# A change to a kernel

A Trainium2 kernel in Tile. Each change is traced through the code before it is run; then its result is given, and at the end why.

## The kernel

This version passes the check below.

~~~python
import math
from contextlib import ExitStack
import concourse.bass as bass
import concourse.tile as tile
from concourse import mybir
from concourse.masks import make_identity
from concourse._compat import with_exitstack
F16 = mybir.dt.float16
F32 = mybir.dt.float32
AF = mybir.ActivationFunctionType
ALU = mybir.AluOpType
AX = mybir.AxisListType
PSUM = bass.MemoryType.PSUM
DRAM = bass.MemoryType.DRAM
P = 128
XS = 16.0
WS = 256.0
KS = 64.0
QS = 16.0
PS = 4096.0
VS = 64.0
@with_exitstack
def tile_decoder(ctx: ExitStack, tc: tile.TileContext, x, cx, Wq1, bq1, Wk1, bk1, Wv1, bv1,
                 Wq, Wk, Wv, Wo, qnw, knw, rw, rb, eb, out):
    nc = tc.nc
    B, S, E = x.shape
    L = cx.shape[1]
    D1, H1 = Wq1.shape[1:]
    G1 = Wk1.shape[2]
    J1 = H1 // G1
    NC = E // P
    KVH = Wk.shape[1] // P
    G = Wq.shape[1] // Wk.shape[1]
    NQ = S // P
    NF = L // P
    REM = L - NF * P
    NT = NF + NQ + 1
    NPAIR = (NT + 1) // 2
    TL = NF // 2
    NEX = rw.shape[0]
    assert NF % 2 == 0 and NQ == 2 and 0 < REM < P and NC == 4 and G == 4 and NT == 15
    M1 = D1 * G1
    const = ctx.enter_context(tc.tile_pool(name="const", bufs=1))
    p1 = ctx.enter_context(tc.tile_pool(name="p1", bufs=1))
    p2 = ctx.enter_context(tc.tile_pool(name="p2", bufs=2))
    pst = ctx.enter_context(tc.tile_pool(name="pst", bufs=3))
    pkv = ctx.enter_context(tc.tile_pool(name="pkv", bufs=4))
    pS = ctx.enter_context(tc.tile_pool(name="pS", bufs=8))
    pP = ctx.enter_context(tc.tile_pool(name="pP", bufs=5))
    dr = ctx.enter_context(tc.tile_pool(name="dr", bufs=1, space=DRAM))
    q_ps = ctx.enter_context(tc.tile_pool(name="q_ps", bufs=2, space=PSUM))
    v_ps = ctx.enter_context(tc.tile_pool(name="v_ps", bufs=2, space=PSUM))
    k_ps = ctx.enter_context(tc.tile_pool(name="k_ps", bufs=1, space=PSUM))
    m_ps = ctx.enter_context(tc.tile_pool(name="m_ps", bufs=1, space=PSUM))
    t_ps = ctx.enter_context(tc.tile_pool(name="t_ps", bufs=2, space=PSUM))
    def tps(name):
        return t_ps.tile([P, 512], F32, tag="t", name=name)
    def split(dst_h, dst_l, src, scale):
        nc.scalar.activation(dst_h, src, AF.Copy, scale=scale)
        nc.vector.scalar_tensor_tensor(dst_l, src, scale, dst_h, ALU.mult, ALU.subtract)
    ident = const.tile([P, P], F32, name="ident")
    make_identity(nc, ident)
    lnps = const.tile([P, 1], F32, name="lnps")
    nc.gpsimd.memset(lnps, math.log(PS))
    mhalf = const.tile([P, 8], F32, name="mhalf")
    nc.gpsimd.memset(mhalf, -0.5)
    kw = const.tile([P, 2], F32, name="kw")
    nc.sync.dma_start(out=kw[:, 0:1], in_=qnw.rearrange("(p o) -> p o", o=1))
    nc.sync.dma_start(out=kw[:, 1:2], in_=knw.rearrange("(p o) -> p o", o=1))
    kwc = const.tile([P, 1], F32, name="kwc")
    nc.vector.scalar_tensor_tensor(kwc, kw[:, 0:1], KS / math.sqrt(P), kw[:, 1:2], ALU.mult, ALU.mult)
    y = [[const.tile([P, E], F32, name=f"y_{b}_{i}") for i in range(NQ)] for b in range(B)]
    W1 = const.tile([P, 2, NC, 3 * M1], F16, name="W1")
    b1 = const.tile([P, 3 * M1], F32, name="b1")
    def prep1():
        bqt = p2.tile([P, D1 * H1], F32, tag="xt", name="bqt")
        nc.sync.dma_start(out=bqt, in_=bq1.rearrange("(o d) h -> o (d h)", o=1).broadcast_to([P, D1 * H1]))
        nc.vector.tensor_reduce(b1[:, 0:M1], bqt.rearrange("p (m j) -> p m j", j=J1), AX.X, ALU.add)
        nc.sync.dma_start(out=b1[:, M1:2 * M1], in_=bk1.rearrange("(o d) h -> o (d h)", o=1).broadcast_to([P, M1]))
        nc.sync.dma_start(out=b1[:, 2 * M1:], in_=bv1.rearrange("(o d) h -> o (d h)", o=1).broadcast_to([P, M1]))
        for c in range(NC):
            wq = pst.tile([P, D1 * H1], F32, tag="st", name=f"w1q_{c}")
            nc.sync.dma_start(out=wq, in_=Wq1[c * P:(c + 1) * P].rearrange("c d h -> c (d h)"))
            wf = p2.tile([P, 3 * M1], F32, tag="w1f", name=f"w1f_{c}", bufs=1)
            nc.sync.dma_start(out=wf[:, M1:2 * M1], in_=Wk1[c * P:(c + 1) * P].rearrange("c d h -> c (d h)"))
            nc.sync.dma_start(out=wf[:, 2 * M1:], in_=Wv1[c * P:(c + 1) * P].rearrange("c d h -> c (d h)"))
            nc.vector.tensor_reduce(wf[:, 0:M1], wq.rearrange("p (m j) -> p m j", j=J1), AX.X, ALU.add)
            split(W1[:, 0, c, :], W1[:, 1, c, :], wf, WS)
    def layernorm(dst, src, name):
        st = p2.tile([P, 6], F32, tag="bnst", name=f"bnst_{name}")
        nc.vector.bn_stats(st, src)
        mv = p2.tile([P, 2], F32, tag="bnmv", name=f"bnmv_{name}")
        nc.vector.bn_aggr(mv, st)
        nc.vector.tensor_scalar(mv[:, 1:2], mv[:, 1:2], 1e-5, None, ALU.add)
        rs = p2.tile([P, 1], F32, tag="bnrs", name=f"bnrs_{name}")
        nc.gpsimd.tensor_tensor(rs, mv[:, 1:2], mhalf[:, 0:1], ALU.pow)
        nc.vector.tensor_scalar(dst, src, mv[:, 0:1], rs, ALU.subtract, ALU.mult)
    def stage1(b, i):
        n = f"{b}_{i}"
        xt = p2.tile([P, E], F32, tag="xt", name=f"xt_{n}")
        nc.sync.dma_start(out=xt, in_=x[b, i * P:(i + 1) * P, :])
        yield
        tp = tps(f"x1tp_{n}")
        for c in range(NC):
            nc.tensor.transpose(tp[:, c * P:(c + 1) * P], xt[:, c * P:(c + 1) * P], ident)
        xT = p1.tile([P, 2, NC * P], F16, tag="xT", name=f"xT_{n}")
        split(xT[:, 0, :], xT[:, 1, :], tp, XS)
        ps = k_ps.tile([P, 512], F32, tag="k", name=f"p1_{n}")
        mm3(ps[:, :3 * M1], [(xT[:, 0, c * P:(c + 1) * P], xT[:, 1, c * P:(c + 1) * P],
                              W1[:, 0, c, :], W1[:, 1, c, :]) for c in range(NC)])
        qkv = p1.tile([P, 3, M1], F32, tag="qkv", name=f"qkv_{n}")
        nc.vector.scalar_tensor_tensor(qkv.rearrange("p a m -> p (a m)"), ps[:, :3 * M1], 1.0 / (XS * WS), b1,
                                       ALU.mult, ALU.add)
        yield
        qv = qkv[:, 0, :].rearrange("p (d g) -> p d g", g=G1)
        kv = qkv[:, 1, :].rearrange("p (d g) -> p d g", g=G1)
        vv = qkv[:, 2, :].rearrange("p (e g) -> p g e", g=G1)
        DH = D1 // 2
        sc = p1.tile([P, D1, D1], F32, tag="sc", name=f"sc_{n}")
        mx = p1.tile([P, 3, D1], F32, tag="mx1", name=f"mx_{n}")
        ot = p1.tile([P, D1, G1], F32, tag="ot", name=f"ot_{n}")
        for k in range(2):
            dd = slice(k * DH, (k + 1) * DH)
            pr = pS.tile([P, DH, D1, G1], F32, tag="S", name=f"pr_{n}_{k}")
            sh = [P, DH, D1, G1]
            nc.vector.tensor_tensor(pr, qv[:, dd].unsqueeze(2).broadcast_to(sh), kv.unsqueeze(1).broadcast_to(sh), ALU.mult)
            nc.vector.tensor_reduce(sc[:, dd], pr, AX.X, ALU.add)
            yield
        nc.vector.tensor_reduce(mx[:, 0, :], sc, AX.X, ALU.max)
        nc.vector.tensor_tensor(sc, sc, mx[:, 0, :].unsqueeze(2).broadcast_to([P, D1, D1]), ALU.subtract)
        nc.scalar.activation(sc, sc, AF.Exp, scale=1.0 / math.sqrt(D1))
        nc.vector.tensor_reduce(mx[:, 1, :], sc, AX.X, ALU.add)
        nc.vector.reciprocal(mx[:, 2, :], mx[:, 1, :])
        for k in range(2):
            dd = slice(k * DH, (k + 1) * DH)
            pr = pS.tile([P, DH, G1, D1], F32, tag="S", name=f"pr2_{n}_{k}")
            sh = [P, DH, G1, D1]
            nc.gpsimd.tensor_tensor(pr, sc[:, dd].unsqueeze(2).broadcast_to(sh), vv.unsqueeze(1).broadcast_to(sh), ALU.mult)
            nc.vector.tensor_reduce(ot[:, dd], pr, AX.X, ALU.add)
            yield
        nc.vector.tensor_tensor(ot, ot, mx[:, 2, :].unsqueeze(2).broadcast_to([P, D1, G1]), ALU.mult)
        nc.vector.tensor_tensor(xt.rearrange("p (m j) -> p m j", j=J1), xt.rearrange("p (m j) -> p m j", j=J1),
                                ot.rearrange("p d g -> p (d g)").unsqueeze(2).broadcast_to([P, M1, J1]), ALU.add)
        layernorm(y[b][i], xt, f"1_{n}")
        yield
    def mm3(dst, quads, start=True, stop=True, skip=False):
        n = len(quads)
        for k, (ah, al, bh, bl) in enumerate(quads):
            nc.tensor.matmul(dst, ah, bh, start=start and k == 0, stop=False, skip_group_check=skip)
            nc.tensor.matmul(dst, ah, bl, start=False, stop=False, skip_group_check=skip)
            nc.tensor.matmul(dst, al, bh, start=False, stop=stop and k == n - 1, skip_group_check=skip)
    Wt = {}
    def wprep_kv(h):
        w = p2.tile([P, 2, NC, 2 * P], F16, tag="wkv", name=f"wkv_{h}")
        Wt["kv", h] = w
        s = pst.tile([P, NC, 2 * P], F32, tag="st", name=f"st_kv_{h}")
        nc.sync.dma_start(out=s[:, :, 0:P], in_=Wk[:, h * P:(h + 1) * P].rearrange("(c p) d -> p c d", p=P))
        nc.sync.dma_start(out=s[:, :, P:], in_=Wv[:, h * P:(h + 1) * P].rearrange("(c p) d -> p c d", p=P))
        split(w[:, 0], w[:, 1], s, WS)
    def wprep_q(h):
        w = p1.tile([P, 2, NC, G * P], F16, tag="wq", name=f"wq_{h}")
        Wt["q", h] = w
        for a in range(0, NC, 2):
            s = pst.tile([P, 2, G * P], F32, tag="st", name=f"st_q_{h}_{a}")
            nc.sync.dma_start(out=s, in_=Wq[a * P:(a + 2) * P, h * G * P:(h + 1) * G * P].rearrange("(c p) d -> p c d", p=P))
            split(w[:, 0, a:a + 2], w[:, 1, a:a + 2], s, WS)
    def wprep_o(h):
        w = p1.tile([P, 2, G, E], F16, tag="wo", name=f"wo_{h}")
        Wt["o", h] = w
        for a in range(0, G, 2):
            s = pst.tile([P, 2, E], F32, tag="st", name=f"st_o_{h}_{a}")
            r0 = (h * G + a) * P
            nc.sync.dma_start(out=s, in_=Wo[r0:r0 + 2 * P, :].rearrange("(c p) d -> p c d", p=P))
            split(w[:, 0, a:a + 2], w[:, 1, a:a + 2], s, WS)
    kvd = [[dr.tile([P, 2 * 2 * NC * P], F16, name=f"kvd_{b}_{p}") for p in range(NPAIR)] for b in range(B)]
    kvt = {}
    RW = 2 * NC * REM
    def nk(t):
        return REM if t == NT - 1 else P
    def kview(tile_, t):
        if t == NT - 1:
            return tile_[:, :RW].rearrange("p (l c k) -> p l c k", l=2, c=NC)
        o = (t % 2) * 2 * NC * P
        return tile_[:, o:o + 2 * NC * P].rearrange("p (l c k) -> p l c k", l=2, c=NC)
    def tiles_of(p):
        return [t for t in (2 * p, 2 * p + 1) if t < NT]
    src = {}
    def kv_load(u, p):
        h, b = divmod(u, B)
        kt = pkv.tile([P, 2 * 2 * NC * P], F16, tag="kv", name=f"kv_{u}_{p}")
        kvt[u, p] = kt
        w = RW if p == NPAIR - 1 else 2 * 2 * NC * P
        if h > 0:
            nc.sync.dma_start(out=kt[:, :w], in_=kvd[b][p][:, :w])
            return
        if p == TL:
            return
        s = pst.tile([P, 2, E], F32, tag="st", name=f"cst_{b}_{p}")
        src[b, p] = s
        if p == NPAIR - 1:
            nc.sync.dma_start(out=s[:REM, 0, :], in_=cx[b, NF * P:, :])
        else:
            nc.sync.dma_start(out=s, in_=cx[b, 2 * p * P:(2 * p + 2) * P, :].rearrange("(t p) e -> p t e", p=P))
    def kv_make(u, p):
        h, b = divmod(u, B)
        if h > 0:
            return
        kt = kvt[u, p]
        for t in tiles_of(p):
            k = nk(t)
            tp = tps(f"kvtp_{b}_{t}")
            for c in range(NC):
                sc = y[b][t - NF][:, c * P:(c + 1) * P] if p == TL else src[b, p][:k, t % 2, c * P:(c + 1) * P]
                nc.tensor.transpose(tp[:, c * k:(c + 1) * k], sc, ident[:k, :k])
            v = kview(kt, t)
            split(v[:, 0], v[:, 1], tp[:, :NC * k].rearrange("p (c k) -> p c k", c=NC), XS)
        w = RW if p == NPAIR - 1 else 2 * 2 * NC * P
        if KVH > 1:
            nc.sync.dma_start(out=kvd[b][p][:, :w], in_=kt[:, :w])
    KT, VT, QT = {}, {}, {}
    PW = XS * WS
    def proj_new(u):
        KT[u] = p2.tile([P, 2, NT * P], F16, tag="KT", name=f"KT_{u}")
        VT[u] = (p2.tile([P, NT, P + 1], F16, tag="Vh", name=f"Vh_{u}"),
                 p2.tile([P, NT, P], F16, tag="Vl", name=f"Vl_{u}"))
        QT[u] = p2.tile([P, 2, G, S], F16, tag="QT", name=f"QT_{u}")
        nc.gpsimd.memset(KT[u][:, :, (NT - 1) * P + REM:], 0.0)
        nc.gpsimd.memset(VT[u][0][:, :, P:], 1.0)
    def kv_proj(u, p):
        h, b = divmod(u, B)
        wkv = Wt["kv", h]
        ts_ = tiles_of(p)
        n = len(ts_)
        k = nk(ts_[0])
        ps = k_ps.tile([P, 2, 2 * P], F32, tag="k", name=f"kvp_{u}_{p}")
        for j, t in enumerate(ts_):
            v = kview(kvt[u, p], t)
            mm3(ps[:k, j, :], [(v[:, 0, c], v[:, 1, c], wkv[:, 0, c], wkv[:, 1, c]) for c in range(NC)])
        ss = p2.tile([P, 2], F32, tag="kss", name=f"kss_{u}_{p}")
        kn = p2.tile([P, 2, P], F32, tag="kn", name=f"kn_{u}_{p}")
        for j in range(n):
            nc.scalar.activation(kn[:k, j, :], ps[:k, j, 0:P], AF.Square, accum_out=ss[:k, j:j + 1])
        rk = p2.tile([P, 2], F32, tag="krk", name=f"krk_{u}_{p}")
        nc.gpsimd.tensor_scalar(ss[:k, :n], ss[:k, :n], 1.0 / P, 1e-6 * PW * PW, ALU.mult, ALU.add)
        nc.gpsimd.tensor_tensor(rk[:k, :n], ss[:k, :n], mhalf[:k, :n], ALU.pow)
        vh, vl = VT[u]
        t0 = ts_[0]
        nc.scalar.activation(vh[:k, t0:t0 + n, 0:P], ps[:k, :n, P:], AF.Copy, scale=VS / PW)
        nc.vector.scalar_tensor_tensor(vl[:k, t0:t0 + n, :], ps[:k, :n, P:], VS / PW, vh[:k, t0:t0 + n, 0:P],
                                       ALU.mult, ALU.subtract)
        nc.vector.tensor_tensor(kn[:k, :n, :], ps[:k, :n, 0:P], rk[:k, :n].unsqueeze(2).broadcast_to([k, n, P]), ALU.mult)
        tp = tps(f"ktp_{u}_{p}")
        for j in range(n):
            nc.tensor.transpose(tp[:, j * k:(j + 1) * k], kn[:k, j, :], ident[:k, :k])
        d = KT[u][:, :, t0 * P:t0 * P + n * k]
        nc.scalar.activation(d[:, 0], tp[:, :n * k], AF.Copy, scale=kwc)
        nc.vector.scalar_tensor_tensor(d[:, 1], tp[:, :n * k], kwc, d[:, 0], ALU.mult, ALU.subtract)
    def q_proj(u, i):
        h, b = divmod(u, B)
        wq = Wt["q", h]
        ps = k_ps.tile([P, G, P], F32, tag="k", name=f"qp_{u}_{i}")
        v = kview(kvt[u, TL], NF + i)
        mm3(ps.rearrange("p g d -> p (g d)"), [(v[:, 0, c], v[:, 1, c], wq[:, 0, c], wq[:, 1, c]) for c in range(NC)])
        ss = p2.tile([P, G], F32, tag="qss", name=f"qss_{u}_{i}")
        qn = p2.tile([P, G, P], F32, tag="qn", name=f"qn_{u}_{i}")
        for g in range(G):
            nc.scalar.activation(qn[:, g, :], ps[:, g, :], AF.Square, accum_out=ss[:, g:g + 1])
        rq = p2.tile([P, G], F32, tag="qrq", name=f"qrq_{u}_{i}")
        nc.gpsimd.tensor_scalar(ss, ss, 1.0 / (P * QS * QS), 1e-6 * PW * PW / (QS * QS), ALU.mult, ALU.add)
        nc.gpsimd.tensor_tensor(rq, ss, mhalf[:, :G], ALU.pow)
        nc.vector.tensor_tensor(qn, ps, rq.unsqueeze(2).broadcast_to([P, G, P]), ALU.mult)
        tp = tps(f"qtp_{u}_{i}")
        for g in range(G):
            nc.tensor.transpose(tp[:, g * P:(g + 1) * P], qn[:, g, :], ident)
        d = QT[u][:, :, :, i * P:(i + 1) * P]
        tv = tp.rearrange("p (g d) -> p g d", g=G)
        nc.scalar.copy(d[:, 0], tv)
        nc.vector.tensor_tensor(d[:, 1], tv, d[:, 0], ALU.subtract)
    CH = 4
    NCH = (NT + CH - 1) // CH
    Sc, Pc, Mx, Mb, Acc, OT = {}, {}, {}, {}, {}, {}
    ES = 1.0 / (KS * QS)
    def qk(n, p):
        u, g = divmod(n, G)
        ts_ = tiles_of(p)
        m = len(ts_)
        ps = q_ps.tile([P, 2, S], F32, tag="q", name=f"s_{n}_{p}")
        kt, qt = KT[u], QT[u]
        for j, t in enumerate(ts_):
            a = kt[:, :, t * P:(t + 1) * P]
            mm3(ps[:, j, :], [(a[:, 0], a[:, 1], qt[:, 0, g], qt[:, 1, g])])
        c, o = divmod(2 * p, CH)
        if o == 0:
            Sc[n, c] = pS.tile([P, CH, S], F32, tag="S", name=f"S_{n}_{c}")
        sv = Sc[n, c][:, o:o + m, :]
        nc.scalar.copy(sv, ps[:, :m, :])
        if p == 0:
            Mx[n] = p2.tile([P, 2, S], F32, tag="M", name=f"M_{n}")
        elif p == 1:
            nc.vector.tensor_tensor(Mx[n], ps, Sc[n, 0][:, 0:2, :], ALU.max)
        elif m == 2:
            nc.vector.tensor_tensor(Mx[n], ps, Mx[n], ALU.max)
        else:
            k = nk(NT - 1)
            nc.vector.tensor_tensor(Mx[n][:k, 0, :], ps[:k, 0, :], Mx[n][:k, 0, :], ALU.max)
    def qmax(n):
        M = Mx.pop(n)
        nc.vector.tensor_tensor(M[:, 0, :], M[:, 0, :], M[:, 1, :], ALU.max)
        mp = m_ps.tile([P, 2, S], F32, tag="m", name=f"mp_{n}")
        for i in range(NQ):
            nc.tensor.transpose(mp[:, 0, i * P:(i + 1) * P], M[:, 0, i * P:(i + 1) * P], ident)
        m = p2.tile([P, NQ], F32, tag="mq", name=f"mq_{n}")
        nc.vector.tensor_reduce(m, mp[:, 0, :].rearrange("p (i k) -> p i k", i=NQ), AX.X, ALU.max)
        for i in range(NQ):
            nc.tensor.transpose(mp[:, 1, i * P:(i + 1) * P], m[:, i:i + 1].broadcast_to([P, P]), ident)
        Mb[n] = mp
    def soft(n, c):
        s = Sc.pop((n, c))
        m = min(CH, NT - c * CH)
        sv = s[:, :m, :]
        nc.vector.tensor_tensor(sv, sv, Mb[n][:, 1, :].unsqueeze(1).broadcast_to([P, m, S]), ALU.subtract)
        pt = pP.tile([P, 2, CH, S], F16, tag="P", name=f"P_{n}_{c}")
        Pc[n, c] = pt
        nc.scalar.activation(pt[:, 0, :m, :], sv, AF.Exp, bias=lnps, scale=ES)
        nc.scalar.activation(sv, sv, AF.Exp, bias=lnps, scale=ES)
        nc.gpsimd.tensor_tensor(pt[:, 1, :m, :], sv, pt[:, 0, :m, :], ALU.subtract)
    def pv(n, t):
        u, g = divmod(n, G)
        vh, vl = VT[u]
        c, o = divmod(t, CH)
        pt = Pc[n, c]
        if t == 0:
            Acc[n] = v_ps.tile([P, 2, 2 * P], F32, tag="v", name=f"o_{n}")
        k = nk(t)
        for i in range(NQ):
            a = Acc[n][:, i, :]
            ph = pt[:k, 0, o, i * P:(i + 1) * P]
            pl = pt[:k, 1, o, i * P:(i + 1) * P]
            nc.tensor.matmul(a[:, :P + 1], ph, vh[:k, t, :], start=t == 0 and i == 0, stop=False, skip_group_check=True)
            nc.tensor.matmul(a[:, :P], ph, vl[:k, t, :], start=False, stop=False, skip_group_check=True)
            nc.tensor.matmul(a[:, :P + 1], pl, vh[:k, t, :], start=False, stop=t == NT - 1 and i == NQ - 1,
                             skip_group_check=True)
    def oevac(n):
        u, g = divmod(n, G)
        a = Acc.pop(n)
        rl = p2.tile([P, NQ], F32, tag="rl", name=f"rl_{n}")
        nc.vector.reciprocal(rl, a[:, :, P])
        o = p2.tile([P, NQ, P], F32, tag="o", name=f"on_{n}")
        nc.vector.tensor_tensor(o, a[:, :, :P], rl.unsqueeze(2).broadcast_to([P, NQ, P]), ALU.mult)
        tp = tps(f"otp_{n}")
        for i in range(NQ):
            nc.tensor.transpose(tp[:, i * P:(i + 1) * P], o[:, i, :], ident)
        if g == 0:
            OT[u] = p2.tile([P, 2, G, S], F16, tag="OT", name=f"OT_{u}")
        d = OT[u]
        nc.scalar.copy(d[:, 0, g, :], tp[:, :S])
        nc.vector.tensor_tensor(d[:, 1, g, :], tp[:, :S], d[:, 0, g, :], ALU.subtract)
    def wout(u, i):
        h, b = divmod(u, B)
        wo = Wt["o", h]
        d = OT[u]
        ps = tps(f"wo_{u}_{i}")
        mm3(ps, [(d[:, 0, g, i * P:(i + 1) * P], d[:, 1, g, i * P:(i + 1) * P], wo[:, 0, g], wo[:, 1, g]) for g in range(G)])
        nc.vector.scalar_tensor_tensor(y[b][i], ps, 1.0 / (VS * WS), y[b][i], ALU.mult, ALU.add)
    rwT = const.tile([P, NC, NEX], F32, name="rwT")
    rbb = const.tile([P, NEX], F32, name="rbb")
    ebt = const.tile([NEX, E], F32, name="ebt")
    def prep3():
        nc.sync.dma_start(out=rbb, in_=rb.rearrange("(o e) -> o e", o=1).broadcast_to([P, NEX]))
        nc.sync.dma_start(out=ebt, in_=eb)
        r = p2.tile([NEX, E], F32, tag="xt", name="rw_in")
        nc.sync.dma_start(out=r, in_=rw)
        tp = tps("rwtp")
        for c in range(NC):
            nc.tensor.transpose(tp[:, c * NEX:(c + 1) * NEX], r[:, c * P:(c + 1) * P], ident[:NEX, :NEX])
        nc.vector.tensor_copy(rwT.rearrange("p c e -> p (c e)"), tp[:, :NC * NEX])
    def stage3(b, i):
        n = f"{b}_{i}"
        x2 = p2.tile([P, E], F32, tag="xt", name=f"x2_{n}")
        layernorm(x2, y[b][i], f"2_{n}")
        tp = tps(f"x2tp_{n}")
        for c in range(NC):
            nc.tensor.transpose(tp[:, c * P:(c + 1) * P], x2[:, c * P:(c + 1) * P], ident)
        xT = p1.tile([P, NC, P], F32, tag="xT", name=f"x2T_{n}")
        nc.scalar.copy(xT.rearrange("p c k -> p (c k)"), tp)
        yield
        lp = tps(f"lg_{n}")
        for c in range(NC):
            nc.tensor.matmul(lp[:, :NEX], xT[:, c, :], rwT[:, c, :], start=c == 0, stop=c == NC - 1)
        w = p1.tile([P, 2, NEX], F32, tag="ew", name=f"ew_{n}")
        v = p1.tile([P, 16], F32, tag="ev", name=f"ev_{n}")
        nc.vector.tensor_tensor(w[:, 0], lp[:, :NEX], rbb, ALU.add)
        nc.vector.tensor_reduce(v[:, 8:9], w[:, 0], AX.X, ALU.max, negate=True)
        nc.scalar.activation(w[:, 0], w[:, 0], AF.Exp, bias=v[:, 8:9], accum_out=v[:, 9:10])
        nc.vector.reciprocal(v[:, 10:11], v[:, 9:10])
        nc.vector.tensor_scalar(w[:, 0], w[:, 0], v[:, 10:11], None, ALU.mult)
        nc.vector.max(v[:, 0:8], w[:, 0])
        nc.vector.match_replace(w[:, 1], v[:, 0:8], w[:, 0], 0.0)
        nc.vector.tensor_tensor(w[:, 1], w[:, 0], w[:, 1], ALU.subtract)
        nc.vector.tensor_reduce(v[:, 11:12], v[:, 0:8], AX.X, ALU.add)
        nc.vector.tensor_scalar(v[:, 12:13], v[:, 11:12], 1.0, None, ALU.add)
        yield
        wp = tps(f"wt_{n}")
        nc.tensor.transpose(wp[:NEX, :P], w[:, 1], ident)
        wT = p1.tile([NEX, P], F32, tag="ewT", name=f"ewT_{n}")
        nc.vector.tensor_copy(wT, wp[:NEX, :P])
        bp = tps(f"bm_{n}")
        nc.tensor.matmul(bp, wT, ebt, start=True, stop=True)
        nc.vector.scalar_tensor_tensor(x2, x2, v[:, 12:13], bp, ALU.mult, ALU.add)
        layernorm(x2, x2, f"3_{n}")
        nc.sync.dma_start(out=out[b, i * P:(i + 1) * P, :], in_=x2)
        yield
    work = []
    def at(pos, f, *a):
        work.append((pos, len(work), lambda: f(*a)))
    def spread(lo, hi, gen, parts):
        for k in range(parts):
            work.append((lo + (hi - lo) * k / parts, len(work), lambda: next(gen, None)))
    U = KVH * B
    at(-30, prep1)
    at(-29, wprep_kv, 0)
    at(-28, wprep_q, 0)
    at(2.7, wprep_o, 0)
    at(-6, prep3)
    for b in range(B):
        for i in range(NQ):
            lo = 2 * i + (-10 if b == 0 else 4 * (b - 2))
            spread(lo, lo + 2, stage1(b, i), 7)
    for h in range(1, KVH):
        at(4 * B * h - 7, wprep_kv, h)
        at(4 * B * h - 6, wprep_q, h)
        at(4 * B * h + 2.7, wprep_o, h)
    for u in range(U):
        h, b = divmod(u, B)
        t0 = 4 * (u - 1)
        at(t0 - 0.01, proj_new, u)
        order = [p for p in range(NPAIR) if p != TL]
        steps = [("kv", p) for p in order]
        lat = [("kv", TL), ("q", 0), ("q", 1)]
        steps = steps + lat if u == 0 else lat + steps
        for k, (what, v) in enumerate(steps):
            pos = t0 + 4.0 * k / len(steps)
            if what == "kv":
                at(pos - 0.8, kv_load, u, v)
                at(pos - 0.2 if h == 0 else pos, kv_make, u, v)
                at(pos, kv_proj, u, v)
            else:
                at(pos, q_proj, u, v)
        for g in range(G):
            n = 4 * u + g
            for p in range(NPAIR):
                at(n + p / NPAIR + 0.001, qk, n, p)
            at(n + 1.0, qmax, n)
            for c in range(NCH):
                at(n + 1.05 + 0.25 * c, soft, n, c)
            for t in range(NT):
                at(n + 1.7 + t / NT, pv, n, t)
            at(n + 2.72, oevac, n)
        for i in range(NQ):
            at(4 * u + 6.1 + 0.5 * i, wout, u, i)
            if h == KVH - 1:
                spread(4 * u + 7.2 + i, 4 * u + 8.2 + i, stage3(b, i), 4)
    for _, _, f in sorted(work, key=lambda w: w[:2]):
        f()
_INS = ['x', 'ctx_4096', 'L0_attn_Wq', 'L0_attn_bq', 'L0_attn_Wk', 'L0_attn_bk', 'L0_attn_Wv', 'L0_attn_bv',
        'L0_xattn_Wq', 'L0_xattn_Wk', 'L0_xattn_Wv', 'L0_xattn_Wo', 'L0_xattn_q_norm_w', 'L0_xattn_k_norm_w',
        'L0_ffn_router_weight', 'L0_ffn_router_bias', 'L0_ffn_expert_bias']
def kernel(**inputs):
    import numpy as _np
    import concourse.bacc as _bacc
    import concourse.tile as _tile
    from concourse import mybir as _mybir
    from concourse.bass_utils import run_bass_kernel_spmd as _run
    nc = _bacc.Bacc("TRN2", target_bir_lowering=False, num_devices=1)
    arrays, args = {}, []
    for name in _INS:
        a = _np.ascontiguousarray(inputs[name])
        arrays[f"in_{name}_dram"] = a
        args.append(nc.dram_tensor(f"in_{name}_dram", a.shape, _mybir.dt.from_np(a.dtype), kind="ExternalInput").ap())
    outs = [(inputs["x"].shape, "float32")]
    for i, (shape, dtype) in enumerate(outs):
        dt = _mybir.dt.from_np(_np.dtype(dtype))
        args.append(nc.dram_tensor(f"out_{i}_dram", shape, dt, kind="ExternalOutput").ap())
    with _tile.TileContext(nc) as tc:
        tile_decoder(tc, *args)
    r = _run(nc, [arrays], core_ids=[0])
    return r.results[0]["out_0_dram"]
~~~

## The check

Each version is built for the chip and then run in the instruction-level simulator with its race detector on. The run must end, and the outputs must be finite and agree with the reference within bounds. A version can fail by a data race, a semaphore race, a deadlock, NaN or inf, wrong values, a read of memory that it has not written, or a refusal by the build. The simulator fills memory that was never written with NaN and refuses most reads of bytes that still belong to an earlier tile. Tile gives a tile its slot at its first write; tiles of one tag take their slots in the order in which the code first writes them, while other ready work may be reordered; a deadlock over slots is found when the kernel is built. The race detector takes semaphore waits and drains, with what follows from them, as order. Queue order serves between TensorE's matmuls and transposes, except in the row-tile case below; on another engine it does not order a compute instruction's write after an earlier compute instruction's read, whatever the distance. It also counts as data races, when nothing orders them, two engines on one PSUM bank and 32-partition quadrant, reads included; two matmuls from different row tiles of one tiling mode into one bank and quadrant; and two Pool instructions in which different Q7 cores both read or both write the same 16 partitions, the cores being counted from each operand's start partition. A wait on an engine's compute instruction covers its earlier compute instructions. Most reads of SBUF or PSUM bytes last written under another tensor's name are refused, padding included.

## Change 1, to the kernel above

~~~diff
--- before.py
+++ after.py
@@ -17,6 +17,7 @@
 WS = 256.0
 KS = 64.0
 QS = 16.0
+CFG = dict(TN=0.25, TD=0.5, T1=0.12, T2=0.16, TPV=1.95, TO=0.3, TS=0.02, TSD=0.15, q=2, v=1, k=1, m=1, t=2, S=8, P=5, VR=19, S1=1.5, S3=0.1, WQ0=-26, U0=-37, U1=-18, TW=0.5, tl=True, uni='qkt', u=6)
 PS = 4096.0
 VS = 64.0
 @with_exitstack
@@ -45,19 +46,21 @@
     p2 = ctx.enter_context(tc.tile_pool(name="p2", bufs=2))
     pst = ctx.enter_context(tc.tile_pool(name="pst", bufs=3))
     pkv = ctx.enter_context(tc.tile_pool(name="pkv", bufs=4))
-    pS = ctx.enter_context(tc.tile_pool(name="pS", bufs=8))
-    pP = ctx.enter_context(tc.tile_pool(name="pP", bufs=5))
+    pS = ctx.enter_context(tc.tile_pool(name="pS", bufs=CFG["S"]))
+    pP = ctx.enter_context(tc.tile_pool(name="pP", bufs=CFG["P"]))
     dr = ctx.enter_context(tc.tile_pool(name="dr", bufs=1, space=DRAM))
-    q_ps = ctx.enter_context(tc.tile_pool(name="q_ps", bufs=2, space=PSUM))
-    v_ps = ctx.enter_context(tc.tile_pool(name="v_ps", bufs=2, space=PSUM))
-    k_ps = ctx.enter_context(tc.tile_pool(name="k_ps", bufs=1, space=PSUM))
-    m_ps = ctx.enter_context(tc.tile_pool(name="m_ps", bufs=1, space=PSUM))
-    t_ps = ctx.enter_context(tc.tile_pool(name="t_ps", bufs=2, space=PSUM))
+    if CFG["uni"]:
+        upool = ctx.enter_context(tc.tile_pool(name="u_ps", bufs=CFG["u"], space=PSUM))
+    q_ps = upool if "q" in CFG["uni"] else ctx.enter_context(tc.tile_pool(name="q_ps", bufs=CFG["q"], space=PSUM))
+    v_ps = upool if "v" in CFG["uni"] else ctx.enter_context(tc.tile_pool(name="v_ps", bufs=CFG["v"], space=PSUM))
+    k_ps = upool if "k" in CFG["uni"] else ctx.enter_context(tc.tile_pool(name="k_ps", bufs=CFG["k"], space=PSUM))
+    m_ps = upool if "m" in CFG["uni"] else ctx.enter_context(tc.tile_pool(name="m_ps", bufs=CFG["m"], space=PSUM))
+    t_ps = upool if "t" in CFG["uni"] else ctx.enter_context(tc.tile_pool(name="t_ps", bufs=CFG["t"], space=PSUM))
     def tps(name):
-        return t_ps.tile([P, 512], F32, tag="t", name=name)
-    def split(dst_h, dst_l, src, scale):
+        return t_ps.tile([P, 512], F32, tag=("u" if "t" in CFG["uni"] else "t"), name=name)
+    def split(dst_h, dst_l, src, scale, eng=None):
         nc.scalar.activation(dst_h, src, AF.Copy, scale=scale)
-        nc.vector.scalar_tensor_tensor(dst_l, src, scale, dst_h, ALU.mult, ALU.subtract)
+        (eng or nc.vector).scalar_tensor_tensor(dst_l, src, scale, dst_h, ALU.mult, ALU.subtract)
     ident = const.tile([P, P], F32, name="ident")
     make_identity(nc, ident)
     lnps = const.tile([P, 1], F32, name="lnps")
@@ -78,14 +81,18 @@
         nc.vector.tensor_reduce(b1[:, 0:M1], bqt.rearrange("p (m j) -> p m j", j=J1), AX.X, ALU.add)
         nc.sync.dma_start(out=b1[:, M1:2 * M1], in_=bk1.rearrange("(o d) h -> o (d h)", o=1).broadcast_to([P, M1]))
         nc.sync.dma_start(out=b1[:, 2 * M1:], in_=bv1.rearrange("(o d) h -> o (d h)", o=1).broadcast_to([P, M1]))
-        for c in range(NC):
-            wq = pst.tile([P, D1 * H1], F32, tag="st", name=f"w1q_{c}")
-            nc.sync.dma_start(out=wq, in_=Wq1[c * P:(c + 1) * P].rearrange("c d h -> c (d h)"))
-            wf = p2.tile([P, 3 * M1], F32, tag="w1f", name=f"w1f_{c}", bufs=1)
-            nc.sync.dma_start(out=wf[:, M1:2 * M1], in_=Wk1[c * P:(c + 1) * P].rearrange("c d h -> c (d h)"))
-            nc.sync.dma_start(out=wf[:, 2 * M1:], in_=Wv1[c * P:(c + 1) * P].rearrange("c d h -> c (d h)"))
-            nc.vector.tensor_reduce(wf[:, 0:M1], wq.rearrange("p (m j) -> p m j", j=J1), AX.X, ALU.add)
-            split(W1[:, 0, c, :], W1[:, 1, c, :], wf, WS)
+        wf = pst.tile([P, 2, NC, M1], F32, tag="st", name="w1kv")
+        nc.sync.dma_start(out=wf[:, 0], in_=Wk1.rearrange("(c p) d h -> p c (d h)", p=P))
+        nc.sync.dma_start(out=wf[:, 1], in_=Wv1.rearrange("(c p) d h -> p c (d h)", p=P))
+        for j in range(2):
+            o = (1 + j) * M1
+            split(W1[:, 0, :, o:o + M1], W1[:, 1, :, o:o + M1], wf[:, j], WS)
+        for c in range(0, NC, 2):
+            wq = pst.tile([P, 2, D1 * H1], F32, tag="st", name=f"w1q_{c}")
+            nc.sync.dma_start(out=wq, in_=Wq1[c * P:(c + 2) * P].rearrange("(c p) d h -> p c (d h)", p=P))
+            wf = p2.tile([P, 2, M1], F32, tag="w1f", name=f"w1f_{c}", bufs=1)
+            nc.vector.tensor_reduce(wf, wq.rearrange("p c (m j) -> p c m j", j=J1), AX.X, ALU.add)
+            split(W1[:, 0, c:c + 2, 0:M1], W1[:, 1, c:c + 2, 0:M1], wf, WS)
     def layernorm(dst, src, name):
         st = p2.tile([P, 6], F32, tag="bnst", name=f"bnst_{name}")
         nc.vector.bn_stats(st, src)
@@ -105,7 +112,7 @@
             nc.tensor.transpose(tp[:, c * P:(c + 1) * P], xt[:, c * P:(c + 1) * P], ident)
         xT = p1.tile([P, 2, NC * P], F16, tag="xT", name=f"xT_{n}")
         split(xT[:, 0, :], xT[:, 1, :], tp, XS)
-        ps = k_ps.tile([P, 512], F32, tag="k", name=f"p1_{n}")
+        ps = k_ps.tile([P, 512], F32, tag=("u" if "k" in CFG["uni"] else "k"), name=f"p1_{n}")
         mm3(ps[:, :3 * M1], [(xT[:, 0, c * P:(c + 1) * P], xT[:, 1, c * P:(c + 1) * P],
                               W1[:, 0, c, :], W1[:, 1, c, :]) for c in range(NC)])
         qkv = p1.tile([P, 3, M1], F32, tag="qkv", name=f"qkv_{n}")
@@ -123,7 +130,7 @@
             dd = slice(k * DH, (k + 1) * DH)
             pr = pS.tile([P, DH, D1, G1], F32, tag="S", name=f"pr_{n}_{k}")
             sh = [P, DH, D1, G1]
-            nc.vector.tensor_tensor(pr, qv[:, dd].unsqueeze(2).broadcast_to(sh), kv.unsqueeze(1).broadcast_to(sh), ALU.mult)
+            (nc.vector if b == 0 and k == 0 else nc.gpsimd).tensor_tensor(pr, qv[:, dd].unsqueeze(2).broadcast_to(sh), kv.unsqueeze(1).broadcast_to(sh), ALU.mult)
             nc.vector.tensor_reduce(sc[:, dd], pr, AX.X, ALU.add)
             yield
         nc.vector.tensor_reduce(mx[:, 0, :], sc, AX.X, ALU.max)
@@ -218,37 +225,51 @@
         if KVH > 1:
             nc.sync.dma_start(out=kvd[b][p][:, :w], in_=kt[:, :w])
     KT, VT, QT = {}, {}, {}
+    kns, qns = {}, {}
     PW = XS * WS
+    kring = [const.tile([P, 2, NT * P], F16, name=f"KT_{i}") for i in range(2)]
+    for i in range(2):
+        nc.gpsimd.memset(kring[i][:, :, (NT - 1) * P + REM:], 0.0)
+    VR = CFG["VR"]
+    vring = [(const.tile([P, 2, P + 2], F16, name=f"Vh_{i}"), const.tile([P, 2, P], F16, name=f"Vl_{i}")) for i in range(VR)]
+    for i in range(VR):
+        nc.gpsimd.memset(vring[i][0][:, :, P:P + 1], 1.0)
+    vcount = [0]
     def proj_new(u):
-        KT[u] = p2.tile([P, 2, NT * P], F16, tag="KT", name=f"KT_{u}")
-        VT[u] = (p2.tile([P, NT, P + 1], F16, tag="Vh", name=f"Vh_{u}"),
-                 p2.tile([P, NT, P], F16, tag="Vl", name=f"Vl_{u}"))
+        KT[u] = kring[u % 2]
         QT[u] = p2.tile([P, 2, G, S], F16, tag="QT", name=f"QT_{u}")
-        nc.gpsimd.memset(KT[u][:, :, (NT - 1) * P + REM:], 0.0)
-        nc.gpsimd.memset(VT[u][0][:, :, P:], 1.0)
     def kv_proj(u, p):
         h, b = divmod(u, B)
         wkv = Wt["kv", h]
         ts_ = tiles_of(p)
         n = len(ts_)
         k = nk(ts_[0])
-        ps = k_ps.tile([P, 2, 2 * P], F32, tag="k", name=f"kvp_{u}_{p}")
+        ps = k_ps.tile([P, 2, 2 * P], F32, tag=("u" if "k" in CFG["uni"] else "k"), name=f"kvp_{u}_{p}")
         for j, t in enumerate(ts_):
             v = kview(kvt[u, p], t)
             mm3(ps[:k, j, :], [(v[:, 0, c], v[:, 1, c], wkv[:, 0, c], wkv[:, 1, c]) for c in range(NC)])
         ss = p2.tile([P, 2], F32, tag="kss", name=f"kss_{u}_{p}")
-        kn = p2.tile([P, 2, P], F32, tag="kn", name=f"kn_{u}_{p}")
+        kn = p2.tile([P, 2, P], F32, tag="kn", name=f"kn_{u}_{p}", bufs=3)
         for j in range(n):
             nc.scalar.activation(kn[:k, j, :], ps[:k, j, 0:P], AF.Square, accum_out=ss[:k, j:j + 1])
         rk = p2.tile([P, 2], F32, tag="krk", name=f"krk_{u}_{p}")
         nc.gpsimd.tensor_scalar(ss[:k, :n], ss[:k, :n], 1.0 / P, 1e-6 * PW * PW, ALU.mult, ALU.add)
         nc.gpsimd.tensor_tensor(rk[:k, :n], ss[:k, :n], mhalf[:k, :n], ALU.pow)
-        vh, vl = VT[u]
-        t0 = ts_[0]
-        nc.scalar.activation(vh[:k, t0:t0 + n, 0:P], ps[:k, :n, P:], AF.Copy, scale=VS / PW)
-        nc.vector.scalar_tensor_tensor(vl[:k, t0:t0 + n, :], ps[:k, :n, P:], VS / PW, vh[:k, t0:t0 + n, 0:P],
+        vh, vl = VT[u, p] = vring[vcount[0] % VR]
+        vcount[0] += 1
+        nc.scalar.activation(vh[:k, :n, 0:P], ps[:k, :n, P:], AF.Copy, scale=VS / PW)
+        nc.vector.scalar_tensor_tensor(vl[:k, :n, :], ps[:k, :n, P:], VS / PW, vh[:k, :n, 0:P],
                                        ALU.mult, ALU.subtract)
+        kns[u, p] = (kn, rk, ps)
+    def kv_n(u, p):
+        kn, rk, ps = kns[u, p]
+        ts_ = tiles_of(p)
+        n, k = len(ts_), nk(ts_[0])
         nc.vector.tensor_tensor(kn[:k, :n, :], ps[:k, :n, 0:P], rk[:k, :n].unsqueeze(2).broadcast_to([k, n, P]), ALU.mult)
+    def kv_tr(u, p):
+        kn = kns.pop((u, p))[0]
+        ts_ = tiles_of(p)
+        n, k, t0 = len(ts_), nk(ts_[0]), ts_[0]
         tp = tps(f"ktp_{u}_{p}")
         for j in range(n):
             nc.tensor.transpose(tp[:, j * k:(j + 1) * k], kn[:k, j, :], ident[:k, :k])
@@ -258,7 +279,7 @@
     def q_proj(u, i):
         h, b = divmod(u, B)
         wq = Wt["q", h]
-        ps = k_ps.tile([P, G, P], F32, tag="k", name=f"qp_{u}_{i}")
+        ps = k_ps.tile([P, G, P], F32, tag=("u" if "k" in CFG["uni"] else "k"), name=f"qp_{u}_{i}")
         v = kview(kvt[u, TL], NF + i)
         mm3(ps.rearrange("p g d -> p (g d)"), [(v[:, 0, c], v[:, 1, c], wq[:, 0, c], wq[:, 1, c]) for c in range(NC)])
         ss = p2.tile([P, G], F32, tag="qss", name=f"qss_{u}_{i}")
@@ -268,7 +289,12 @@
         rq = p2.tile([P, G], F32, tag="qrq", name=f"qrq_{u}_{i}")
         nc.gpsimd.tensor_scalar(ss, ss, 1.0 / (P * QS * QS), 1e-6 * PW * PW / (QS * QS), ALU.mult, ALU.add)
         nc.gpsimd.tensor_tensor(rq, ss, mhalf[:, :G], ALU.pow)
+        qns[u, i] = (qn, rq, ps)
+    def q_n(u, i):
+        qn, rq, ps = qns[u, i]
         nc.vector.tensor_tensor(qn, ps, rq.unsqueeze(2).broadcast_to([P, G, P]), ALU.mult)
+    def q_tr(u, i):
+        qn = qns.pop((u, i))[0]
         tp = tps(f"qtp_{u}_{i}")
         for g in range(G):
             nc.tensor.transpose(tp[:, g * P:(g + 1) * P], qn[:, g, :], ident)
@@ -278,13 +304,13 @@
         nc.vector.tensor_tensor(d[:, 1], tv, d[:, 0], ALU.subtract)
     CH = 4
     NCH = (NT + CH - 1) // CH
-    Sc, Pc, Mx, Mb, Acc, OT = {}, {}, {}, {}, {}, {}
+    Sc, Pc, Mx, Mb, Acc, Ont, OT = {}, {}, {}, {}, {}, {}, {}
     ES = 1.0 / (KS * QS)
     def qk(n, p):
         u, g = divmod(n, G)
         ts_ = tiles_of(p)
         m = len(ts_)
-        ps = q_ps.tile([P, 2, S], F32, tag="q", name=f"s_{n}_{p}")
+        ps = q_ps.tile([P, 2, S], F32, tag=("u" if "q" in CFG["uni"] else "q"), name=f"s_{n}_{p}")
         kt, qt = KT[u], QT[u]
         for j, t in enumerate(ts_):
             a = kt[:, :, t * P:(t + 1) * P]
@@ -304,13 +330,18 @@
             k = nk(NT - 1)
             nc.vector.tensor_tensor(Mx[n][:k, 0, :], ps[:k, 0, :], Mx[n][:k, 0, :], ALU.max)
     def qmax(n):
+        M = Mx[n]
+        nc.vector.tensor_tensor(M[:, 0, :], M[:, 0, :], M[:, 1, :], ALU.max)
+    def qmax_t(n):
         M = Mx.pop(n)
-        nc.vector.tensor_tensor(M[:, 0, :], M[:, 0, :], M[:, 1, :], ALU.max)
-        mp = m_ps.tile([P, 2, S], F32, tag="m", name=f"mp_{n}")
+        mp = m_ps.tile([P, 2, S], F32, tag=("u" if "m" in CFG["uni"] else "m"), name=f"mp_{n}")
         for i in range(NQ):
             nc.tensor.transpose(mp[:, 0, i * P:(i + 1) * P], M[:, 0, i * P:(i + 1) * P], ident)
         m = p2.tile([P, NQ], F32, tag="mq", name=f"mq_{n}")
         nc.vector.tensor_reduce(m, mp[:, 0, :].rearrange("p (i k) -> p i k", i=NQ), AX.X, ALU.max)
+        Mb[n] = (mp, m)
+    def qmax_b(n):
+        mp, m = Mb[n]
         for i in range(NQ):
             nc.tensor.transpose(mp[:, 1, i * P:(i + 1) * P], m[:, i:i + 1].broadcast_to([P, P]), ident)
         Mb[n] = mp
@@ -326,19 +357,20 @@
         nc.gpsimd.tensor_tensor(pt[:, 1, :m, :], sv, pt[:, 0, :m, :], ALU.subtract)
     def pv(n, t):
         u, g = divmod(n, G)
-        vh, vl = VT[u]
+        vh, vl = VT[u, t // 2]
+        v1, v0 = vh[:, t % 2, 0:P + 1], vl[:, t % 2, :]
         c, o = divmod(t, CH)
         pt = Pc[n, c]
         if t == 0:
-            Acc[n] = v_ps.tile([P, 2, 2 * P], F32, tag="v", name=f"o_{n}")
+            Acc[n] = v_ps.tile([P, 2, 2 * P], F32, tag=("u" if "v" in CFG["uni"] else "v"), name=f"o_{n}")
         k = nk(t)
         for i in range(NQ):
             a = Acc[n][:, i, :]
             ph = pt[:k, 0, o, i * P:(i + 1) * P]
             pl = pt[:k, 1, o, i * P:(i + 1) * P]
-            nc.tensor.matmul(a[:, :P + 1], ph, vh[:k, t, :], start=t == 0 and i == 0, stop=False, skip_group_check=True)
-            nc.tensor.matmul(a[:, :P], ph, vl[:k, t, :], start=False, stop=False, skip_group_check=True)
-            nc.tensor.matmul(a[:, :P + 1], pl, vh[:k, t, :], start=False, stop=t == NT - 1 and i == NQ - 1,
+            nc.tensor.matmul(a[:, :P + 1], ph, v1[:k], start=t == 0 and i == 0, stop=False, skip_group_check=True)
+            nc.tensor.matmul(a[:, :P], ph, v0[:k], start=False, stop=False, skip_group_check=True)
+            nc.tensor.matmul(a[:, :P + 1], pl, v1[:k], start=False, stop=t == NT - 1 and i == NQ - 1,
                              skip_group_check=True)
     def oevac(n):
         u, g = divmod(n, G)
@@ -347,20 +379,22 @@
         nc.vector.reciprocal(rl, a[:, :, P])
         o = p2.tile([P, NQ, P], F32, tag="o", name=f"on_{n}")
         nc.vector.tensor_tensor(o, a[:, :, :P], rl.unsqueeze(2).broadcast_to([P, NQ, P]), ALU.mult)
+        Ont[n] = o
+    def o_tr(n):
+        u, g = divmod(n, G)
+        o = Ont.pop(n)
         tp = tps(f"otp_{n}")
         for i in range(NQ):
             nc.tensor.transpose(tp[:, i * P:(i + 1) * P], o[:, i, :], ident)
-        if g == 0:
-            OT[u] = p2.tile([P, 2, G, S], F16, tag="OT", name=f"OT_{u}")
-        d = OT[u]
-        nc.scalar.copy(d[:, 0, g, :], tp[:, :S])
-        nc.vector.tensor_tensor(d[:, 1, g, :], tp[:, :S], d[:, 0, g, :], ALU.subtract)
+        d = OT[n] = p2.tile([P, 2, S], F16, tag="OT", name=f"OT_{n}", bufs=6)
+        nc.scalar.copy(d[:, 0, :], tp[:, :S])
+        nc.vector.tensor_tensor(d[:, 1, :], tp[:, :S], d[:, 0, :], ALU.subtract)
     def wout(u, i):
         h, b = divmod(u, B)
         wo = Wt["o", h]
-        d = OT[u]
+        d = [OT[4 * u + g] for g in range(G)]
         ps = tps(f"wo_{u}_{i}")
-        mm3(ps, [(d[:, 0, g, i * P:(i + 1) * P], d[:, 1, g, i * P:(i + 1) * P], wo[:, 0, g], wo[:, 1, g]) for g in range(G)])
+        mm3(ps, [(d[g][:, 0, i * P:(i + 1) * P], d[g][:, 1, i * P:(i + 1) * P], wo[:, 0, g], wo[:, 1, g]) for g in range(G)])
         nc.vector.scalar_tensor_tensor(y[b][i], ps, 1.0 / (VS * WS), y[b][i], ALU.mult, ALU.add)
     rwT = const.tile([P, NC, NEX], F32, name="rwT")
     rbb = const.tile([P, NEX], F32, name="rbb")
@@ -387,8 +421,8 @@
         lp = tps(f"lg_{n}")
         for c in range(NC):
             nc.tensor.matmul(lp[:, :NEX], xT[:, c, :], rwT[:, c, :], start=c == 0, stop=c == NC - 1)
-        w = p1.tile([P, 2, NEX], F32, tag="ew", name=f"ew_{n}")
-        v = p1.tile([P, 16], F32, tag="ev", name=f"ev_{n}")
+        w = p1.tile([P, 2, NEX], F32, tag="ew", name=f"ew_{n}", bufs=2)
+        v = p1.tile([P, 16], F32, tag="ev", name=f"ev_{n}", bufs=2)
         nc.vector.tensor_tensor(w[:, 0], lp[:, :NEX], rbb, ALU.add)
         nc.vector.tensor_reduce(v[:, 8:9], w[:, 0], AX.X, ALU.max, negate=True)
         nc.scalar.activation(w[:, 0], w[:, 0], AF.Exp, bias=v[:, 8:9], accum_out=v[:, 9:10])
@@ -402,7 +436,7 @@
         yield
         wp = tps(f"wt_{n}")
         nc.tensor.transpose(wp[:NEX, :P], w[:, 1], ident)
-        wT = p1.tile([NEX, P], F32, tag="ewT", name=f"ewT_{n}")
+        wT = p1.tile([NEX, P], F32, tag="ewT", name=f"ewT_{n}", bufs=2)
         nc.vector.tensor_copy(wT, wp[:NEX, :P])
         bp = tps(f"bm_{n}")
         nc.tensor.matmul(bp, wT, ebt, start=True, stop=True)
@@ -417,15 +451,16 @@
         for k in range(parts):
             work.append((lo + (hi - lo) * k / parts, len(work), lambda: next(gen, None)))
     U = KVH * B
-    at(-30, prep1)
-    at(-29, wprep_kv, 0)
-    at(-28, wprep_q, 0)
+    T1, T2, TPV, TO, TS, TSD = [CFG[k] for k in ("T1", "T2", "TPV", "TO", "TS", "TSD")]
+    at(-41, wprep_kv, 0)
+    at(-39, prep1)
+    at(CFG["WQ0"], wprep_q, 0)
     at(2.7, wprep_o, 0)
-    at(-6, prep3)
+    at(30, prep3)
     for b in range(B):
         for i in range(NQ):
-            lo = 2 * i + (-10 if b == 0 else 4 * (b - 2))
-            spread(lo, lo + 2, stage1(b, i), 7)
+            lo = -38 + i * 8 if b == 0 else 4 * (b - 1) - CFG["S1"] + 1.6 * i
+            spread(lo, lo + (8 if b == 0 else 1.6), stage1(b, i), 7)
     for h in range(1, KVH):
         at(4 * B * h - 7, wprep_kv, h)
         at(4 * B * h - 6, wprep_q, h)
@@ -433,33 +468,42 @@
     for u in range(U):
         h, b = divmod(u, B)
         t0 = 4 * (u - 1)
-        at(t0 - 0.01, proj_new, u)
+        at(-41 if u == 0 else t0 - 0.01, proj_new, u)
         order = [p for p in range(NPAIR) if p != TL]
         steps = [("kv", p) for p in order]
         lat = [("kv", TL), ("q", 0), ("q", 1)]
-        steps = steps + lat if u == 0 else lat + steps
+        steps = steps + lat if h == 0 else lat + steps
         for k, (what, v) in enumerate(steps):
             pos = t0 + 4.0 * k / len(steps)
+            if u == 0:
+                pos = CFG["U0"] + (CFG["U1"] - CFG["U0"]) * k / 8 if k < 9 else -4 + k * 0.1
             if what == "kv":
-                at(pos - 0.8, kv_load, u, v)
+                at(-40 if u == 0 and k == 0 else pos - 0.8, kv_load, u, v)
                 at(pos - 0.2 if h == 0 else pos, kv_make, u, v)
                 at(pos, kv_proj, u, v)
+                at(pos + CFG["TN"], kv_n, u, v)
+                at(pos + CFG["TD"], kv_tr, u, v)
             else:
                 at(pos, q_proj, u, v)
+                at(pos + CFG["TN"], q_n, u, v)
+                at(pos + CFG["TD"], q_tr, u, v)
         for g in range(G):
             n = 4 * u + g
             for p in range(NPAIR):
                 at(n + p / NPAIR + 0.001, qk, n, p)
             at(n + 1.0, qmax, n)
+            at(n + 1.0 + T1, qmax_t, n)
+            at(n + 1.0 + T2, qmax_b, n)
             for c in range(NCH):
-                at(n + 1.05 + 0.25 * c, soft, n, c)
+                at(n + 1.0 + T2 + TS + TSD * c, soft, n, c)
             for t in range(NT):
-                at(n + 1.7 + t / NT, pv, n, t)
-            at(n + 2.72, oevac, n)
+                at(n + TPV + t / NT, pv, n, t)
+            at(n + TPV + 1.02, oevac, n)
+            at(n + TPV + 1.02 + TO, o_tr, n)
         for i in range(NQ):
-            at(4 * u + 6.1 + 0.5 * i, wout, u, i)
+            at(4 * u + 4.05 + TPV + TO + CFG["TW"] + 0.5 * i, wout, u, i)
             if h == KVH - 1:
-                spread(4 * u + 7.2 + i, 4 * u + 8.2 + i, stage3(b, i), 4)
+                spread(4 * u + 7.6 + CFG["S3"] * i, 4 * u + 8.6 + CFG["S3"] * i, stage3(b, i), 4)
     for _, _, f in sorted(work, key=lambda w: w[:2]):
         f()
 _INS = ['x', 'ctx_4096', 'L0_attn_Wq', 'L0_attn_bq', 'L0_attn_Wk', 'L0_attn_bk', 'L0_attn_Wv', 'L0_attn_bv',
@@ -481,7 +525,7 @@
     for i, (shape, dtype) in enumerate(outs):
         dt = _mybir.dt.from_np(_np.dtype(dtype))
         args.append(nc.dram_tensor(f"out_{i}_dram", shape, dt, kind="ExternalOutput").ap())
-    with _tile.TileContext(nc) as tc:
+    with _tile.TileContext(nc, schedule_with_timeline_sim=CFG["tl"]) as tc:
         tile_decoder(tc, *args)
     r = _run(nc, [arrays], core_ids=[0])
     return r.results[0]["out_0_dram"]
~~~

### Trace

1. Hunks in order.
 - CFG constants.
 - PSUM pools: one pool `upool` with tag "u" (6 bufs) serves q, k and t; v and m keep 1 buf each.
 - `split` gains `eng`; no call uses it.
 - `prep1`: batched loads through "st" and "w1f".
 - `stage1`: tag "u" for `ps`; first product partly on gpsimd.
 - K and V move into const rings `kring` (2) and `vring` (19); `kv_proj` splits into `kv_proj`, `kv_n`, `kv_tr`; `kn` gets 3 bufs.
 - `q_proj` splits into `q_proj`, `q_n`, `q_tr`.
 - `qmax` splits in three; `pv` reads `vring`; `oevac` splits off `o_tr`; OT becomes per n with 6 bufs.
 - `ew`, `ev`, `ewT` get 2 bufs.
 - The `work` positions change; the step order becomes `steps + lat if h == 0 else lat + steps`.
 - `schedule_with_timeline_sim` is set.

2. PSUM space. Every PSUM tile is 512 fp32 wide per partition, one 2 KiB bank. 6 + 1 + 1 = 8 banks, which is what the Trainium skill's PSUM page gives per partition. It fits exactly.

3. `prep1`. `wf[:, 0]` and `wf[:, 1]` fill W1 columns M1 to 3*M1 for all c. The loop over c = 0, 2 fills columns 0 to M1. All of W1 is written. `wq` takes 2*D1*H1 columns, matching two row blocks. The gpsimd product reads and writes only SBUF. These close.

4. Does the V ring overwrite live data? Its entries are const tiles, so trace order decides. NT = 15, so NF = 12, TL = 6, NPAIR = 8, and eight entries are used per u. Entry i of u is reused by entry i+3 of u+2 (i <= 4), or entry i-5 of u+3.
 - With h = 0 throughout: entry 0 of u is last read at 4u+3+1.95+1/15 = 4u+5.017 and rewritten at 4(u+1)+0.4*3 = 4u+5.2. Entry 4: read 4u+5.55, rewritten 4u+6.8.
 - With h > 0 the first entry is p = 6: last read 4u+5.817, rewritten 4u+6.0.
 - The later entries go to u+3, at 4u+8 or after.
 The one-column is set once over both tiles, and `vh[:k, :n, 0:P]` never touches it. The ring holds.

5. K ring. `kring[u % 2]` is last read by `qk(4u+3, 7)` at 4u+3.876 and rewritten from 4u+4.5. The padding is zeroed once and `d` stops at (NT-1)*P+REM. Closed.

6. Accumulator with one buffer. `pv(n+1, 0)` stands at n+2.95 and `oevac(n)` at n+2.97. Can this block? The new tile waits for the release of `Acc[n]`, which needs `oevac(n)`. That needs only `pv(n, 0..14)`, the last at n+2.883, plus an `o` slot freed by earlier `o_tr` calls. No cycle; VectorE work can go ahead.

7. Single buffers with inverted positions. `wprep_q(1)` is at 4B-6, while `q_proj(B-1, 1)`, the last reader of `wq_0`, is now at 4(B-2)+3.6 = 4B-4.4. The new `wq` waits for that reader. Does the reader need an "st" slot held meanwhile? The last "st" load of that unit (p = 7) is at 4B-6.4, before the two `wq` loads; TL takes none. No cycle. `wprep_o(h)` at 4Bh+2.7 likewise waits for `wout(Bh-1, 1)` at 4Bh+3.3, which needs no "st".

8. Other slots. P tiles: `soft(n+1, 3)` at n+2.63 waits for `pv(n, 11)` at n+2.683, which is independent of it. OT: the seventh tile, 4u+6, is written at 4u+9.27, after `wout(u, 1)` at 4u+7.3. `mp`: last `soft` at n+1.63, next `qmax_t` at n+2.12. `kn`: held 0.5 with steps 0.4 apart, three buffers. A "u" bank held by `kv_proj` is released by `kv_n`, which needs only `ps` and `rk`. All close.

9. `prep3` now sits at 30. `stage3` of the first final-head unit starts at 4(KVH-1)B+7.6. Whether that follows 30 depends on KVH and B, which the printed lines leave out. It is open.

10. Is QT complete before `qk` reads it? `qk` uses `qt[:, 0, g]` and `qt[:, 1, g]`, all S = 256 columns, so both `q_tr(u, 0)` and `q_tr(u, 1)` must come first.
 - u = 0: the q steps are k = 8 and 9. k = 8 stands at -18, k = 9 at -4+0.9 = -3.1; with TD the last is at -2.6. `qk(0, 0)` is at 0.001. Fine.
 - u = 1 with h = 0, which needs B >= 2; the branches on b in `stage1` and in its spread are written for several batches. t0 = 0. `steps + lat` has 7+3 = 10 entries, and ("q", 1) is k = 9, so pos = 4.0*9/10 = 3.6. `at(pos + CFG["TD"], q_tr, u, v)` gives 4.1.
 - `qk(4, 0)` stands at `n + p / NPAIR + 0.001` = 4.001. It is traced before `q_tr(1, 1)`.
 - ("q", 0) is k = 8: 3.2+0.5 = 3.7, so QT_1 has its slot and columns 0 to 127 only.

11. What does that read meet? Columns 128 to 255 of QT_1 are written by `nc.scalar.copy(d[:, 0], tv)` and the following subtraction, both inside `q_tr(1, 1)` at 4.1. Tile takes dependencies in traced order, so `qk(4, 0)` carries no wait for them; the later write waits for the matmul instead. QT_0 is still live (`qk(3, 7)` at 3.876 comes after 3.7), so QT_1 has the second QT slot, which no earlier QT tile filled. The matmul's moving operand thus contains unwritten bytes, NaN-filled in the simulator, whatever the schedule.

12. Later units with h > 0 put q first: ("q", 1) at k = 2 gives t0+0.8+0.5 = 4u-2.7, well before 4u. In such units the order is right; the fault is in u >= 1 with h = 0.

13. Forecast. The slot inversions of steps 6 and 7 have no cycle, and step 9 depends on unprinted sizes. Step 10 is certain for B >= 2 and is met at the first `qk` of unit 1: a read of half a QT tile that is never written before it. A NaN report is the nearest alternative name for the same fault.

Verdict before the run: it reads memory that it has not written, or goes out of bounds (chance of passing: 7 in 100).

### Result

The version read memory that it had not written, or went out of bounds.

~~~text
RuntimeError: Attempt to read data for sbuf tensor QT_1_934 (id: 164) accessed memory that's partially uninitialized
~~~

## Trying a fix

Steps 10 and 11 found this fault. QT_1 in the message is QT[1], half filled: q_tr(1, 1) stands at 4.1, qk(4, 0) at 4.001. The number 934 and id 164 are labels. The repair must trace q_tr before the unit's first qk. Step 9's open prep3 order is bounded likewise.

~~~diff
--- before.py
+++ after.py
@@ -457,5 +457,5 @@
     at(CFG["WQ0"], wprep_q, 0)
     at(2.7, wprep_o, 0)
-    at(30, prep3)
+    at(min(30, 4 * B * (KVH - 1) + 7), prep3)
     for b in range(B):
         for i in range(NQ):
@@ -487,5 +487,5 @@
                 at(pos, q_proj, u, v)
                 at(pos + CFG["TN"], q_n, u, v)
-                at(pos + CFG["TD"], q_tr, u, v)
+                at(min(pos + CFG["TD"], t0 + 3.95), q_tr, u, v)
         for g in range(G):
             n = 4 * u + g
~~~

For u >= 1 with h = 0, q_n of block 1 stands at t0+3.85, q_tr at t0+3.95 and qk at t0+4.001, so all 256 columns are written first. Unit 0 and the h > 0 units keep their places. No tile or bank is added. The failing version reached a read in the simulator, so its slots closed at build. The shifted transpose alters the order of the six u banks slightly, and a later fault may have been hidden. Chance of passing: 84 in 100.

The patched version passed the check.

The run confirms that tracing `q_tr` at t0+3.95, ahead of `qk` at t0+4.001, cures the fault; the patched version was not run on a chip. The patch gives up 0.15 of the spacing of block 1's transpose in units u >= 1 with h = 0. Moving `lat` one entry earlier in `steps` would put that transpose at t0+3.7, which was not tried. The front of `steps` would not do for these units: `kv_make(u, TL)` would stand at t0-0.2, while `stage1` writes the last `y` block of that batch at about t0+1.47. The `prep3` bound guards against left-out sizes, was not tested alone, and may change nothing.

## Why change 1 failed

The rule comes from the code and the message: the bytes that a matmul reads must be written, in traced order, before it. Work is traced in sorted position order, and Tile keeps the order of a read and a write that it is given. Before the change, `lat` stood first for u > 0 and `q_proj` did its own transposes, the second block at t0 + 0.8, well ahead of the unit's first `qk`.

A chip would be harmed too (not run): the program itself puts the read first, so the first scores of queries 128 to 255 come from stale bytes.

The trace in hindsight. Step 10 decided it, and step 11 follows it to the unwritten half. Step 1 slips in "v and m keep 1 buf each": `v_ps` had `bufs=2` before and drops to `v=1`, the single buffer that step 6 goes on to examine.

Step 10 took B >= 2 from the code's branches; the tensor's name in the message confirms that unit. Step 9 rested on KVH and B, which are left out. The patched version bounds `prep3` at `4 * B * (KVH - 1) + 7`, ahead of the first `stage3` at 4(KVH-1)B+7.6 for any sizes, so its pass does not tell whether 30 alone would have done. The slot doubts of steps 6 to 8 are settled for the build, since the failing version reached the simulator.

To carry over. When a change reorders work by computed positions and splits a producer into delayed parts, compute the position of the producer's last part for every branch and compare it with the first reader's. Tile keeps the traced order of a read and a write of the same bytes, even when it puts the read before the write.
